# A change to a kernel

A Trainium2 kernel in raw Bass. Each change is traced through the code before it is run; then its result is given, and at the end why.

## The inputs

From the reference program:

~~~python
kernel_name = 'mk_gnn_resnorm_d4_gnn_r8_47f09b'
~~~

The reference program's inputs, by name, type and shape:

~~~text
x: float32 [6250, 128]
src: int32 [100000]
dst: int32 [100000]
edge_attr_64: float32 [100000, 64]
edge_weight: float32 [100000]
L0_gnn_w1: float32 [128, 128]
L0_gnn_b1: float32 [128]
L0_gnn_w2: float32 [128, 128]
L0_gnn_b2: float32 [128]
L1_gnn_hyperedge_weight: float32 [2500]
L1_gnn_W: float32 [128, 128]
L1_gnn_b: float32 [128]
L3_gnn_Wh_w: float32 [64, 128]
L3_gnn_Wh_b: float32 [128]
L3_gnn_Wn_w: float32 [256, 128]
L3_gnn_Wn_b: float32 [128]
L3_gnn_w_e: float32 [128, 1]
L3_gnn_ft_w: float32 [128, 128]
L3_gnn_ft_b: float32 [128]
~~~

## The kernel

This version passes the check below. Parts that the changes do not touch are left out, as marked.

~~~python
import concourse.bass as bass
from concourse import mybir
from contextlib import ExitStack, contextmanager
FP32 = mybir.dt.float32
BF16 = mybir.dt.bfloat16
I32 = mybir.dt.int32
ALU = mybir.AluOpType
ACT = mybir.ActivationFunctionType
AX = mybir.AxisListType
P = 128
N, D = 6250, 128
E, DE = 100000, 64
M = 2500
NB = -(-N // P)
NP = NB * P
U = 16
HALF = U // 2
NI = -(-E // (P * U))
NT = NI * U
FULL = E // P
REST = E - FULL * P
CH = -(-NT // P)
WIN = P
PARK = NP
AW = NP + WIN
U3 = 32
BT = -(-(FULL + 1 + NB) // U3) * U3
ROW = DE + 4
MB = -(-M // P)
MH = M - (MB - 1) * P
# ... lines 31 to 34 left out
G = 4
RG = U // G
NG = NT // G
META = 4
assert NT % G == 0 and BT % META == 0
assert Q3 == 2 * G and U3 // G % RG == 0
assert NI == NB
class Names:
    pass
@contextmanager
def phase(nc, name, semaphores):
    made, S = [], {}
    for s in semaphores.split():
        base, _, n = s.partition("*")
        got = [nc.alloc_semaphore(f"{name}_{base}{k if n else ''}") for k in range(int(n or 1))]
        made += got
        S[base] = got if n else got[0]
    with nc.Block() as block:
        yield S, block
    nc.clear_and_free_semaphores(made)
    nc.all_engine_barrier()
def hold(eng, sem, value):
    eng.wait_ge(sem, value)
    eng.nop(nofuse=True)
def chain(eng, sem):
    count = [0]
    def step(ins):
        count[0] += 1
        ins.then_inc(sem, 1)
        eng.wait_ge(sem, count[0])
    return step
def window_starts(nc, engine, m, at, count):
    return nc.values_load_multi_w_load_instructions(m.startI[0:1, bass.ds(at, count)], engines=[engine], min_val=0, max_val=PARK,
                                                    skip_runtime_bounds_check_because="clamped to PARK")[1]
def node_view(dram, rows, width=D):
    return dram[0:rows, :].rearrange("(b p) d -> p b d", p=P)
def prepare(nc, m, a):
    nat = m.scratch
    w3 = CH * P
    natI = [nat[:, k * w3:(k + 1) * w3].bitcast(I32).rearrange("p (c e) -> p c e", e=P) for k in range(2)]
    natF = [nat[:, (2 + k) * w3:(3 + k) * w3].rearrange("p (c e) -> p c e", e=P) for k in range(3)]
    with phase(nc, "prepare", "filled loaded_edges loaded_x loaded_w iota dve hw_row consts nat transposed evacuated "
                              "diag replicated rep_used span_ready wT wT_used prefilled fill hist_ready "
                              "hist_used degree root scaled stored") as (S, block):
        FT = (CH - 1) * P
        LT = FULL - FT
        @block.sync
        def _(sp):
            sp.wait_ge(S["filled"], 6)
            for k, e in enumerate((a.src, a.dst)):
                sp.dma_start(natI[k][:, 0:CH - 1, :], e[0:FT * P].rearrange("(c p e) -> p c e", p=P, e=P)).then_inc(S["loaded_edges"], 16)
                sp.dma_start(natI[k][0:LT, CH - 1, :], e[FT * P:FULL * P].rearrange("(p e) -> p e", e=P)).then_inc(S["loaded_edges"], 16)
                sp.dma_start(natI[k][LT:LT + 1, CH - 1, 0:REST], e[FULL * P:E].rearrange("(p e) -> p e", p=1)).then_inc(S["loaded_edges"], 16)
            e = a.ew
            sp.dma_start(natF[2][:, 0:CH - 1, :], e[0:FT * P].rearrange("(c p e) -> p c e", p=P, e=P)).then_inc(S["loaded_edges"], 16)
            sp.dma_start(natF[2][0:LT, CH - 1, :], e[FT * P:FULL * P].rearrange("(p e) -> p e", e=P)).then_inc(S["loaded_edges"], 16)
# ... lines 91 to 103 left out
            sp.dma_start(m.hwn[:, 0:MB - 1], a.hw[0:(MB - 1) * P].rearrange("(b p) -> p b", p=P)).then_inc(S["loaded_w"], 16)
            sp.dma_start(m.hwn[0:MH, MB - 1:MB], a.hw[(MB - 1) * P:M].rearrange("(p o) -> p o", o=1)).then_inc(S["loaded_w"], 16)
# ... lines 106 to 115 left out
        def _(act):
            act.dma_start(m.side[:, 0:M], a.hw.rearrange("(o n) -> o n", o=1).broadcast_to([P, M])).then_inc(S["hw_row"], 16)
# ... lines 118 to 124 left out
        def _(pool):
            nc.gpsimd.iota(m.iotaI[:, :], pattern=[[1, P]], base=0, channel_multiplier=0).then_inc(S["iota"], 1)
            nc.gpsimd.iota(m.pidxI[:, :], pattern=[[0, 1]], base=0, channel_multiplier=1).then_inc(S["iota"], 1)
            nc.gpsimd.iota(m.tI[:, :], pattern=[[1, BT]], base=0, channel_multiplier=0).then_inc(S["iota"], 1)
# ... lines 129 to 134 left out
        def _(v):
# ... lines 136 to 143 left out
            step(V.memset(m.ones[:, :], 1.0))
            step(V.memset(m.zerob[:, :], 0.0))
            step(V.memset(m.zerof[:, :], 0.0))
            step(V.memset(m.lasthe[:, :], float(M - 1)))
            v.wait_ge(S["iota"], 3)
            step(V.tensor_copy(m.iota[:, :], m.iotaI[:, :]))
            step(V.tensor_copy(m.iotab[:, :], m.iotaI[:, :]))
            step(V.tensor_copy(m.pidx[:, :], m.pidxI[:, :]))
            step(V.tensor_scalar(m.ident[:, :], m.iota[:, :], m.pidx[:, 0:1], None, ALU.is_equal))
            step(V.tensor_copy(m.identb[:, :], m.ident[:, :]))
            V.tensor_scalar(m.tri[:, :], m.iota[:, :], m.pidx[:, 0:1], None, ALU.is_gt).then_inc(S["consts"], 1)
# ... lines 155 to 158 left out
            step(V.tensor_reduce(m.tmin[:, :], natF[1], AX.X, ALU.min))
            real = natI[0].bitcast(FP32)
            step(V.scalar_tensor_tensor(real, natF[1], PAD, natF[1], ALU.is_lt, ALU.mult))
            step(V.tensor_reduce(m.tmax[:, :], real, AX.X, ALU.max))
            V.tensor_scalar(m.tmin[:, :], m.tmin[:, :], float(PARK), None, ALU.min).then_inc(S["span_ready"], 1)
            v.wait_ge(S["span_ready"], 1)
            for n in range(3 * CH):
                k, c = n // CH, n % CH
                w = min(P, NT - c * P)
                v.wait_ge(S["transposed"], n + 1)
                V.tensor_copy((m.src, m.dst, m.ew)[k][:, c * P:c * P + w], m.ps[:, n % 4, 0:w]).then_inc(S["evacuated"], 1)
            for n in range(2 * CH):
                c, top = n // 2, n % 2
                w = min(P, NT - c * P)
                if n >= 2:
                    v.wait_ge(S["replicated"], n - 1)
                V.tensor_scalar(m.oh[:, n % 2, :], m.ident[:, :], (m.tmin, m.tmax)[top][:, c:c + 1], None, ALU.mult).then_inc(S["diag"], 1)
                v.wait_ge(S["replicated"], n + 1)
                four = m.ps[:, n % 4, 0:w].rearrange("p (t g) -> p t g", g=G)
                V.tensor_reduce((m.gstart, m.glast)[top][:, c * (P // G):c * (P // G) + w // G], four, AX.X,
                                (ALU.min, ALU.max)[top]).then_inc(S["rep_used"], 1)
            v.wait_ge(S["rep_used"], 2 * CH)
            step(V.tensor_tensor(m.glast[0:1, :], m.glast[0:1, :], m.gstart[0:1, :], ALU.subtract))
            step(V.tensor_reduce(m.small[0:1, 0:1], m.glast[0:1, :], AX.X, ALU.max))
# ... lines 183 to 185 left out
            row = m.tabs[0:1, 0:NG]
            step(V.tensor_copy(m.tF[:, :], m.tI[:, :]))
            step(V.tensor_scalar(row, m.gstart[0:1, :], float(M), None, ALU.is_lt))
            step(V.tensor_tensor(row, row, m.tF[0:1, 0:NG], ALU.mult))
            step(V.tensor_reduce(m.small[0:1, 1:2], row, AX.X, ALU.max))
            step(V.tensor_scalar(m.small[0:1, 1:2], m.small[0:1, 1:2], float(U // G), None, ALU.add))
            step(V.tensor_copy(m.smallI[0:1, 1:2], m.small[0:1, 1:2]))
            step(V.tensor_scalar(m.smallI[0:1, 1:2], m.smallI[0:1, 1:2], 2, None, ALU.arith_shift_right))
            for idx, hi, lo in ((m.dst, m.dhi, m.dlo), (m.src, m.shi, m.slo)):
                step(V.tensor_copy(m.wide, idx[:, 0:NT]))
                step(V.tensor_scalar(m.wide, m.wide, 7, None, ALU.arith_shift_right))
                step(V.tensor_copy(hi, m.wide))
                step(V.scalar_tensor_tensor(lo, hi, -float(P), idx[:, 0:NT], ALU.mult, ALU.add))
            step(V.memset(m.shi[:, FULL + 1:NT], 999.0))
# ... lines 200 to 202 left out
            step(V.tensor_copy(m.side[:, M:AW], m.side[:, M - 1:M].to_broadcast([P, AW - M])))
            with v.Fori(0, NI) as i:
                for h in range(2):
                    v.wait_ge(S["hist_used"], i * 2 + h + 1)
                    cols = bass.ds(i * U + h * HALF, HALF)
                    V.tensor_tensor(m.ohhi[:, h * HALF:(h + 1) * HALF, :],
                                    m.dhi[:, cols].unsqueeze(2).to_broadcast([P, HALF, NB]),
                                    m.iota[:, 0:NB].unsqueeze(1).to_broadcast([P, HALF, NB]), ALU.is_equal).then_inc(S["hist_ready"], 1)
                    for k in range(HALF):
                        V.tensor_scalar(m.ohlo[:, h * HALF + k, :], m.iotab[:, :], m.dlo[:, bass.ds(i * U + h * HALF + k, 1)],
# ... lines 213 to 219 left out
            V.tensor_tensor(m.t[:, :, :], m.x[:, :, :], m.dinv[:, :].unsqueeze(2).to_broadcast([P, NB, D]), ALU.mult).then_inc(S["scaled"], 1)
        @block.tensor
        def _(pe):
            T = nc.tensor
# ... lines 224 to 226 left out
            for n in range(3 * CH):
                k, c = n // CH, n % CH
                w = min(P, NT - c * P)
                if n >= 4:
                    pe.wait_ge(S["evacuated"], n - 3)
                T.transpose(m.ps[:, n % 4, 0:w], natF[k][0:w, c, :], m.ident[0:w, 0:w]).then_inc(S["transposed"], 1)
            pe.wait_ge(S["loaded_w"], 16 * 17)
            for k, src in enumerate((m.w1, m.w2, m.W)):
                T.transpose(m.ps[:, 4 + k, 0:P], src[:, :], m.ident[:, :]).then_inc(S["wT"], 1)
            for n in range(2 * CH):
                w = min(P, NT - n // 2 * P)
                pe.wait_ge(S["diag"], n + 1)
                pe.wait_ge(S["evacuated"], 3 * CH)
                if n >= 4:
                    pe.wait_ge(S["rep_used"], n - 3)
                T.matmul(m.ps[:, n % 4, 0:w], m.ones[:, :], m.oh[:, n % 2, 0:w], start=True, stop=True).then_inc(S["replicated"], 1)
            T.matmul(m.ps[:, 7, 0:NB], m.zerob[:, :], m.zerob[:, 0:NB], start=True, stop=False)
            with pe.Fori(0, NI) as i:
                for h in range(2):
                    for k in range(HALF):
                        pe.wait_ge(S["hist_ready"], i * 2 * (HALF + 1) + h * (HALF + 1) + k + 2)
                        last = T.matmul(m.ps[:, 7, 0:NB], m.ohlo[:, h * HALF + k, :], m.ohhi[:, h * HALF + k, :],
                                        start=False, stop=False)
                    last.then_inc(S["hist_used"], 1)
            T.matmul(m.ps[:, 7, 0:NB], m.zerob[:, :], m.zerob[:, 0:NB], start=False, stop=True).then_inc(S["hist_used"], 1)
def aggregate(nc, m, a, name, table, idx, dst_order, iters, weight=None, side=None, last_he=False, meta=None):
    off, NQ = m.off, U // G
    g = m.gather[:, 0:U * D].rearrange("p (t d) -> p t d", d=D)
    with phase(nc, name, f"landed*{U} idx_ready used onehot added round dve side picked reg meta") as (S, block):
        def iterations(eng):
            if isinstance(iters, int):
                return iters
            return eng.value_load(iters, min_val=1, max_val=NI if dst_order else BT // U)
        def loops(eng, body, head=None):
            def bases(i, n, made):
                body(eng.snap(i * U), eng.snap(n), eng.snap(n * U), i, eng.snap(made))
            if not dst_order:
                if head:
                    head(None, None)
                with eng.Fori(0, iterations(eng)) as i:
                    bases(i, i, i * NQ)
                return
            R, I = eng.value_load(m.smallI[0:1, 0:1], min_val=1, max_val=NB + 1), iterations(eng)
            with eng.Fori(0, R) as r:
                if head:
                    head(r, r * I)
                with eng.Fori(0, I) as i:
                    bases(i, r * I + i, (r * I + i + r) * NQ)
# ... lines 275 to 283 left out
        def _(act):
            def body(t0, n, nt, i, made):
                for q in range(NQ):
                    cols, here = bass.ds(t0 + G * q, G), slice(G * q, G * q + G)
                    act.wait_ge(S["used"], n * NQ + q + 1)
                    if last_he:
                        nc.scalar.activation(m.clampf[:, here], idx[:, cols], ACT.Relu, scale=-1.0, bias=m.lasthe[:, 0:1]).then_inc(S["reg"], 1)
                        act.wait_ge(S["reg"], n * NQ + q + 1)
                        nc.scalar.activation(m.idx[:, here], m.clampf[:, here], ACT.Identity, scale=-1.0,
                                             bias=m.lasthe[:, 0:1]).then_inc(S["idx_ready"], 1)
                    else:
                        nc.scalar.copy(m.idx[:, here], idx[:, cols]).then_inc(S["idx_ready"], 1)
            loops(act, body)
        @block.gpsimd
        def _(pool):
            def body(t0, n, nt, i, made):
                for q in range(NQ):
                    hold(pool, S["idx_ready"], n * NQ + q + 1)
                    for k in range(G * q, G * q + G):
                        nc.gpsimd.indirect_dma_start(g[:, k, :], None, table,
                                                     bass.IndirectOffsetOnAxis(m.idx[:, k:k + 1], 0)).then_inc(S["landed"][k], 16)
            loops(pool, body)
        @block.tensor
        def _(pe):
            pe.sem_inc(S["used"], NQ)
            def body(t0, n, nt, i, made):
                for k in range(U):
                    q, e = k // G, k % G
                    if e == 0:
                        pe.wait_ge(S["onehot"], made + q + 1)
                        if dst_order:
                            pe.wait_ge(S["added"], n * NQ + q + 1)
                        else:
# ... lines 317 to 323 stand in the diff
                        last.then_inc(S["used"], 1)
            loops(pe, body)
        @block.vector
        def _(v):
            V = nc.vector
# ... lines 329 to 334 stand in the diff
                step(V.memset(m.shift[:, :], 0.0))
                step(V.memset(off[:, NT:NT + U], 0.0))
# ... lines 337 to 343 stand in the diff
                    k = bass.ds(t0 + G * q + e, 1)
                    last = V.tensor_scalar(m.oh[:, G * q + e, :], m.iota[:, :], off[:, k], weight[:, k], ALU.is_equal, ALU.mult)
                last.then_inc(S["onehot"], 1)
            def head(r, n):
                if dst_order:
                    gs = m.glast[:, :]
                    V.tensor_scalar(gs, m.gstart[:, :], m.shift[:, 0:1], float(PARK), ALU.add, ALU.min).then_inc(S["round"], 1)
                    v.wait_ge(S["round"], r * 4 + 1)
                    V.tensor_copy(m.startI[0:1, 0:NG], gs[0:1, :]).then_inc(S["round"], 1)
                    V.tensor_tensor(off[:, 0:NT].rearrange("p (t g) -> p t g", g=G), m.dst[:, 0:NT].rearrange("p (t g) -> p t g", g=G),
                                    gs.unsqueeze(2).to_broadcast([P, NG, G]), ALU.subtract).then_inc(S["round"], 1)
                    V.tensor_scalar(m.shift[:, :], m.shift[:, :], float(WIN), None, ALU.add).then_inc(S["round"], 1)
                    hold(v, S["round"], r * 4 + 4)
                for q in range(NQ):
                    if dst_order:
                        v.wait_ge(S["used"], n * NQ + q + 1)
                    onehots(0, q)
            def body(t0, n, nt, i, made):
                if dst_order:
                    start = window_starts(nc, mybir.EngineType.DVE, m, i * NQ, NQ)
                else:
                    start = window_starts(nc, mybir.EngineType.DVE, m, t0, U)
                if side:
                    for q in range(NQ):
                        side.quarter(v, n, q, start[q], made, S)
                for q in range(NQ):
                    v.wait_ge(S["used"], n * NQ + q + 1 + NQ)
                    onehots(t0 + U, q)
# ... lines 372 to 378 stand in the diff
                        w = m.agg[:, bass.ds(start[G * q + e], WIN)]
                        V.tensor_tensor(w, w, m.ps[:, q, e * P:(e + 1) * P], ALU.add).then_inc(S["added"], 1)
                if side:
                    side.iteration(v, i, t0, n, nt, S)
            loops(v, body, head)
# ... lines 384 to 391 stand in the diff
        V.tensor_tensor(m.junk[:, :, :], m.oh[:, G * q:G * q + G, :],
                        m.side[:, bass.ds(start, WIN)].unsqueeze(1).to_broadcast([P, G, WIN]), ALU.mult).then_inc(S["picked"], 1)
        v.wait_ge(S["picked"], n * 2 * NQ + 2 * q + 1)
        V.tensor_reduce(m.picked[:, G * q:G * q + G], m.junk[:, :, :], AX.X, ALU.add).then_inc(S["picked"], 1)
        v.wait_ge(S["picked"], n * 2 * NQ + 2 * q + 2)
    def iteration(self, v, i, t0, n, nt, S):
        m, V = self.m, self.nc.vector
        V.tensor_scalar(m.tabs[:, 0:NT], m.shi, m.iota[:, bass.ds(i, 1)], None, ALU.is_equal, ALU.add,
                        accum_out=m.cnt[:, bass.ds(i, 1)]).then_inc(S["side"], 1)
        cols = bass.ds(t0, U)
        V.tensor_tensor(m.hwe[:, cols], m.hwe[:, cols], m.picked[:, :], ALU.add).then_inc(S["side"], 1)
        v.wait_ge(S["side"], n * 2 + 2)
class BucketRanks:
    def __init__(self, nc, m):
        self.nc, self.m = nc, m
    def before(self, v, step, S):
        step(self.nc.vector.memset(self.m.rank[:, :], 0.0))
    def quarter(self, v, n, q, start, made, S):
        pass
    def iteration(self, v, i, t0, n, nt, S):
        m, V = self.m, self.nc.vector
        mask, cum = m.tabs[:, 0:NT], m.cum
        b = bass.ds(i, 1)
        V.tensor_scalar(mask, m.shi, m.iota[:, b], None, ALU.is_equal).then_inc(S["side"], 1)
        v.wait_ge(S["side"], n * 3 + 1)
        V.tensor_tensor_scan(cum, m.ones[:, 0:1].to_broadcast([P, NT]), mask, m.first[:, b], ALU.mult, ALU.add).then_inc(S["side"], 1)
        hold(v, S["side"], n * 3 + 2)
        V.copy_predicated(m.rank[:, 0:NT], mask.bitcast(I32), cum).then_inc(S["side"], 1)
        v.wait_ge(S["side"], n * 3 + 3)
def bucket_starts(nc, m):
    with phase(nc, "starts", "dve cnt_in_psum ends ends_in_psum") as (S, block):
        @block.vector
        def _(v):
            V, step = nc.vector, chain(v, S["dve"])
            v.wait_ge(S["cnt_in_psum"], 2)
            step(V.tensor_copy(m.bI[:, :], m.ps[:, 0, 0:NB]))
            step(V.tensor_scalar(m.bF[:, :], m.bI[:, :], float(P - 1), None, ALU.add))
            step(V.tensor_copy(m.bI[:, :], m.bF[:, :]))
            step(V.tensor_scalar(m.bI[:, :], m.bI[:, :], 7, None, ALU.arith_shift_right))
            step(V.tensor_copy(m.bF[:, :], m.bI[:, :]))
            step(V.tensor_tensor_scan(m.ends[:, :], m.ones[:, 0:1].to_broadcast([P, NB]), m.bF[:, :], 0.0, ALU.mult, ALU.add))
            step(V.tensor_tensor(m.bF[:, :], m.ends[:, :], m.bF[:, :], ALU.subtract))
            step(V.tensor_scalar(m.bF[:, :], m.bF[:, :], float(P), -1.0, ALU.mult, ALU.add))
            step(V.tensor_tensor(m.first[:, :], m.bF[:, :], m.ps[:, 1, 0:NB], ALU.add))
            for col, u, sh in ((2, U, 4), (3, U3, 5)):
                step(V.tensor_scalar(m.small[0:1, col:col + 1], m.ends[0:1, NB - 1:NB], float(u - 1), None, ALU.add))
                step(V.tensor_copy(m.smallI[0:1, col:col + 1], m.small[0:1, col:col + 1]))
                step(V.tensor_scalar(m.smallI[0:1, col:col + 1], m.smallI[0:1, col:col + 1], sh, None, ALU.arith_shift_right))
# ... lines 440 to 443 left out
        def _(pe):
            nc.tensor.matmul(m.ps[:, 0, 0:NB], m.ones[:, :], m.cnt[:, :], start=True, stop=True).then_inc(S["cnt_in_psum"], 1)
# ... lines 446 to 448 left out
def bucket_edges(nc, m, a):
    NQ, QT = 4, U // 4
    lo = m.gather[:, 0:U * P].rearrange("p (t n) -> p t n", n=P)
    hi = m.cumhi
    with phase(nc, "bucket", f"attr*{NQ} meta*{NQ} idx_ready scattered*{U} ready used_half weighed dve degree root started") as (S, block):
# ... lines 454 to 456 left out
        def _(sp):
            def quarter(i, q):
                t0 = 4 * q
                sp.dma_start(m.erow[:, t0:t0 + QT, 0:DE],
                             a.attr[bass.ds((i * U + t0) * P, QT * P), :].rearrange("(t p) d -> p t d", p=P)).then_inc(S["attr"][q], 16)
            for q in range(NQ):
                quarter(0, q)
            with sp.Fori(1, NI - 1) as i:
                for q in range(NQ):
                    for k in range(QT * q, QT * q + QT):
                        hold(sp, S["scattered"][k], i * 16)
                    quarter(i, q)
            i = NI - 1
            for q in range(NQ):
                for k in range(QT * q, QT * q + QT):
                    hold(sp, S["scattered"][k], i * 16)
# ... lines 473 to 479 left out
        def _(act):
            def body(i, tiles):
                for h in range(2):
# ... lines 483 to 486 left out
                    nc.scalar.copy(m.idx[:, h * HALF:(h + 1) * HALF], m.rank[:, bass.ds(i * U + h * HALF, HALF)]).then_inc(S["idx_ready"], 1)
                    for q in (2 * h, 2 * h + 1):
                        w = min(QT, tiles - q * QT)
                        c4, r4 = bass.ds(i * U + q * QT, w), m.erow[:, QT * q:QT * q + w, :]
# ... lines 491 to 500 left out
        def _(pool):
            def scatter(k, n):
                nc.gpsimd.indirect_dma_start(a.bucketed, bass.IndirectOffsetOnAxis(m.idx[0:n, k:k + 1], 0), m.erow[0:n, k, :],
                                             None).then_inc(S["scattered"][k], 16)
            with pool.Fori(0, NI - 1) as i:
                for q in range(NQ):
                    hold(pool, S["idx_ready"], i * 2 + q // 2 + 1)
                    hold(pool, S["attr"][q], i * 16 + 16)
                    hold(pool, S["meta"][q], i * 3 + 3)
# ... lines 510 to 513 left out
            for q in range(NQ):
# ... lines 515 to 521 left out
        def _(v):
            V, step = nc.vector, chain(v, S["dve"])
            v.sem_inc(S["used_half"], 2)
            with v.Fori(0, NI) as i:
                for h in range(2):
                    v.wait_ge(S["used_half"], i * 2 + h + 1)
                    cols = bass.ds(i * U + h * HALF, HALF)
                    hh = hi[:, h * HALF:(h + 1) * HALF, :]
                    V.tensor_tensor(hh, m.shi[:, cols].unsqueeze(2).to_broadcast([P, HALF, NB]),
                                    m.iota[:, 0:NB].unsqueeze(1).to_broadcast([P, HALF, NB]), ALU.is_equal).then_inc(S["weighed"], 1)
                    v.wait_ge(S["weighed"], i * 2 + h + 1)
                    V.tensor_tensor(hh, hh, m.hwe[:, cols].unsqueeze(2).to_broadcast([P, HALF, NB]), ALU.mult).then_inc(S["ready"], 1)
                    for k in range(HALF):
                        V.tensor_scalar(lo[:, h * HALF + k, :], m.iota[:, :], m.slo[:, bass.ds(i * U + h * HALF + k, 1)],
# ... lines 536 to 541 left out
        def _(pe):
            nc.tensor.matmul(m.ps[:, 7, 0:NB], m.zerof[:, :], m.zerof[:, 0:NB], start=True, stop=False).then_inc(S["started"], 1)
            with pe.Fori(0, NI) as i:
                for h in range(2):
                    for k in range(HALF):
                        pe.wait_ge(S["ready"], i * 2 * (HALF + 1) + h * (HALF + 1) + k + 2)
                        last = nc.tensor.matmul(m.ps[:, 7, 0:NB], lo[:, h * HALF + k, :], hi[:, h * HALF + k, :],
                                                start=False, stop=False)
                    last.then_inc(S["used_half"], 1)
# ... lines 551 to 553 left out
def bcast(cols):
    return cols.unsqueeze(2).to_broadcast([P, cols.shape[1], D])
def agg_blocks(nc, m, name, blocks, ub, rhs, use, after, store, clear=True, extra=None):
    slots = m.gather[:, 0:ub * P].rearrange("p (j n) -> p j n", n=P)
    with phase(nc, name, "slot in_psum emptied dve done stored cleared") as (S, block):
        @block.scalar
        def _(act):
            with act.Fori(0, blocks // ub) as i:
                for j in range(ub):
                    act.wait_ge(S["in_psum"], i * ub + j + 1)
                    nc.scalar.copy(slots[:, j, :], m.agg[:, bass.ds((i * ub + j) * P, P)]).then_inc(S["slot"], 1)
# ... lines 565 to 598 left out
def row_blocks(nc, m, name, rows, rhs, width, use, before, after, hidden=None):
    v3 = lambda k: m.gather[:, k * UB * P:(k + 1) * UB * P].rearrange("p (j n) -> p j n", n=P)
    row, col, hid = v3(0), v3(1), v3(2)
    with phase(nc, name, "rows_ok row turned col hid_psum hid out emptied_t emptied_h emptied dve") as (S, block):
# ... lines 603 to 605 left out
        def _(act):
            act.wait_ge(S["rows_ok"], 1)
            with act.Fori(0, NB // UB) as i:
                for j in range(UB):
                    act.wait_ge(S["turned"], i * UB + j + 1)
                    nc.scalar.copy(row[:, j, :], rows[:, bass.ds(i * UB + j, 1), :].rearrange("p o d -> p (o d)")).then_inc(S["row"], 1)
# ... lines 612 to 654 left out
def layernorm(nc, m, name, store, before=None, after=None):
    sq = m.gather[:, 0:NB * D].rearrange("p (b d) -> p b d", d=D)
    halves = (slice(0, NB // 2), slice(NB // 2, NB))
    with phase(nc, name, "dve centered squared var root done stored") as (S, block):
        @block.vector
        def _(v):
# ... lines 661 to 664 left out
            step(V.tensor_reduce(mean, m.x[:, :, :], AX.X, ALU.add))
            step(V.tensor_scalar(mean, mean, 1.0 / D, None, ALU.mult))
            for h in halves:
                V.tensor_tensor(m.x[:, h, :], m.x[:, h, :], bcast(mean[:, h]), ALU.subtract).then_inc(S["centered"], 1)
            for k, h in enumerate(halves):
                v.wait_ge(S["squared"], k + 1)
                step(V.tensor_reduce(rstd[:, h], sq[:, h, :], AX.X, ALU.add))
            V.tensor_scalar(rstd[:, :], rstd[:, :], 1.0 / D, 1e-5, ALU.mult, ALU.add).then_inc(S["var"], 1)
# ... lines 673 to 675 left out
            step(V.tensor_tensor(m.x[:, :, :], m.x[:, :, :], bcast(rstd[:, :]), ALU.mult))
# ... lines 677 to 693 left out
def windows_of_buckets(nc, m):
    with phase(nc, "windows", "dve cmp in_psum") as (S, block):
        @block.vector
        def _(v):
            V, step = nc.vector, chain(v, S["dve"])
            V.tensor_scalar(m.tabs[0:NB, :], m.tF[0:NB, :], m.endp[0:NB, 0:1], None, ALU.is_ge).then_inc(S["cmp"], 1)
            v.wait_ge(S["in_psum"], 2)
            for k in range(2):
                step(V.tensor_scalar(m.start[:, k * (BT // 2):(k + 1) * (BT // 2)], m.ps[:, k, 0:BT // 2], float(P), None, ALU.mult))
# ... lines 703 to 710 left out
        def _(pe):
            pe.wait_ge(S["cmp"], 1)
            for k in range(2):
                nc.tensor.matmul(m.ps[:, k, 0:BT // 2], m.ones[0:NB, :], m.tabs[0:NB, k * (BT // 2):(k + 1) * (BT // 2)],
                                 start=True, stop=True).then_inc(S["in_psum"], 1)
def attend(nc, m, a):
    J = U3 // G
    C = U3 // Q3
# ... lines 719 to 722 left out
    with phase(nc, "attend", f"rows*{RG} landed*{J} idx_ready used now turned copied onehot hidden summed scored "
                             "max_in max_turned max_new max_spread max_set negated expd z weights added masked fell distance reset") as (S, block):
# ... lines 725 to 736 left out
        def _(sp):
            def body(i, slots, exists):
                n0 = snap(sp, i * J)
                for s in slots:
                    if not (isinstance(i, int) and s < RG):
                        hold(sp, S["turned"], n0 + (s - RG + 1))
                    k = s % RG * G
                    sp.dma_start(attr[:, k:k + G, :],
                                 a.bucketed[bass.ds((i * U3 + s * G) * P, G * P), 0:DE].rearrange("(t p) d -> p t d", p=P)).then_inc(S["rows"][s % RG], 16)
            run(sp, body, 0)
        @block.gpsimd
        def _(pool):
            def body(i, slots, exists):
                n0 = snap(pool, i * J)
                for s in slots:
                    hold(pool, S["idx_ready"], n0 + (s + 1))
                    if not isinstance(i, int):
                        hold(pool, S["used"], n0 + (s - J + 1))
                    for k in range(G * s, G * s + G):
                        nc.gpsimd.indirect_dma_start(g[:, k, :], None, a.table2,
                                                     bass.IndirectOffsetOnAxis(m.idx[:, k:k + 1], 0)).then_inc(S["landed"][s], 16)
            run(pool, body, 0)
        @block.scalar
        def _(act):
            A = nc.scalar
            def cast(j, tile):
                A.copy(m.idx[:, j * G:(j + 1) * G], m.dst[:, bass.ds(tile, G)]).then_inc(S["idx_ready"], 1)
            for j in range(J):
                cast(j, j * G)
            def body(i, slots, exists):
                n0, q0 = snap(act, i * J), snap(act, i * C)
                t0 = snap(act, i * U3)
                for s in slots:
                    if exists(s):
                        reached(act, S["weights"], n0 + (s - J + 1))
                        A.copy(m.now[:, s * G:(s + 1) * G], m.off[:, bass.ds(t0 + s * G, G)]).then_inc(S["now"], 1)
# ... lines 773 to 777 left out
                        reached(act, S["onehot"], n0 + s)
                        for e in range(G):
                            last = A.activation(m.junk[:, e, :], m.iota[:, :], ACT.Square, scale=-1.0, bias=m.now[:, s * G + e:s * G + e + 1])
                        last.then_inc(S["distance"], 1)
                        act.wait_ge(S["distance"], n0 + (s + 1))
                        reached(act, S["turned"], n0 + (s - 2 + 1))
                        A.activation(m.ohb[:, G * h:G * h + G, :], m.junk[:, 0:G, :], ACT.Relu, scale=-1.0, bias=m.ones[:, 0:1]).then_inc(S["onehot"], 1)
# ... lines 785 to 801 left out
        def _(pe):
            T = nc.tensor
            def body(i, slots, exists):
                n0, q0 = snap(pe, i * J), snap(pe, i * C)
                t0, c0, a0, r0 = snap(pe, i * U3), snap(pe, i * 2 * J), snap(pe, i * G * J), snap(pe, i * (J // RG) * 16)
                for s in slots:
                    if exists(s):
                        h = s % 2
                        hold(pe, S["rows"][s % RG], r0 + (s // RG + 1) * 16)
                        pe.wait_ge(S["onehot"], n0 + (s + 1))
                        if not (isinstance(i, int) and s < 2):
                            hold(pe, S["copied"], c0 + 2 * (s - 2 + 1))
# ... lines 814 to 816 left out
                        for e in range(G):
                            last = T.transpose(m.psb[:, h, (4 + e) * P:(5 + e) * P], m.ohb[:, G * h + e, :], m.identb[:, :])
                        last.then_inc(S["turned"], 1)
# ... lines 820 to 824 left out
                    if exists(r):
                        h = r % 2
                        start = window_starts(nc, mybir.EngineType.PE, m, t0 + r * G, G)
                        pe.wait_ge(S["copied"], c0 + 2 * (r + 1))
                        reached(pe, S["summed"], n0 + (r - 2 + 1))
                        for e in range(G):
                            out = m.ps[:, 2 + h, e * P:(e + 1) * P]
                            T.matmul(out, m.eT[:, 2 * h + e // 2, :], m.Wh[:, e % 2, :], start=True, stop=False)
                            last = T.matmul(out, m.ohT[:, G * h + e, :], m.side[:, bass.ds(start[e], P)], start=False, stop=True)
                        last.then_inc(S["hidden"], 1)
                    if s % 2 and exists(s - 3):
                        pe.wait_ge(S["max_new"], q0 + (q + 1))
                        T.matmul(m.ps[:, 7, 0:1], m.ones[0:1, :], m.mnew[0:1, 0:1], start=True, stop=True).then_inc(S["max_spread"], 1)
                    r = s - 4
                    if exists(r):
                        h = r % 2
                        pe.wait_ge(S["weights"], n0 + (r + 1))
                        reached(pe, S["added"], a0 + G * (r - 2 + 1))
                        for e in range(G):
                            last = T.matmul(m.ps[:, 4 + h, e * P:(e + 1) * P], g[:, r % J * G + e, 0:D], m.oh[:, G * h + e, :], start=True, stop=True)
                        last.then_inc(S["used"], 1)
            run(pe, body, 4)
        @block.vector
        def _(v):
# ... lines 849 to 852 left out
            def body(i, slots, exists):
                n0, q0, q2 = snap(v, i * J), snap(v, i * C), snap(v, i * 2 * C)
                t0, a0, l0 = snap(v, i * U3), snap(v, i * G * J), snap(v, i * 16 * G)
                for s in slots:
                    q = (s - 4) // 2
                    if s % 2 == 0 and exists(s - 4):
                        v.wait_ge(S["max_turned"], q0 + (q + 1))
                        V.tensor_reduce(m.mnew[0:1, 1:2], m.ps[0:1, 6, 0:P], AX.X, ALU.max).then_inc(S["max_set"], 1)
# ... lines 861 to 863 left out
                    if exists(r):
                        h, q5 = r % 2, r // 2
                        v.wait_ge(S["expd"], q2 + 2 * (q5 + 1))
                        if r % 2 == 0:
                            reached(v, S["z"], q0 + q5)
                            k = q5 % C
                            V.tensor_scalar(m.z[:, 0:1], m.z[:, 0:1], m.c[:, k:k + 1], m.zq[:, k % 2:k % 2 + 1], ALU.mult, ALU.add).then_inc(S["z"], 1)
                        reached(v, S["used"], n0 + (r - 2 + 1))
                        for e in range(G):
                            k = r % J * G + e
                            last = V.tensor_scalar(m.oh[:, G * h + e, :], m.iota[:, :], m.now[:, k:k + 1], m.p[:, k:k + 1], ALU.is_equal, ALU.mult)
                        last.then_inc(S["weights"], 1)
                    r6 = s - 6
                    if exists(r6):
                        start = window_starts(nc, mybir.EngineType.DVE, m, t0 + r6 * G, G)
                        v.wait_ge(S["used"], n0 + (r6 + 1))
                    def add(e):
                        if exists(r6):
                            reached(v, S["added"], a0 + (r6 * G + e))
                            w, ps = m.agg[:, bass.ds(start[e], WIN)], m.ps[:, 4 + r6 % 2, e * P:(e + 1) * P]
                            if r6 % 2 == 0 and e == 0:
                                k = r6 // 2 % C
                                V.scalar_tensor_tensor(w, w, m.c[:, k:k + 1], ps, ALU.mult, ALU.add).then_inc(S["added"], 1)
                            else:
                                V.tensor_tensor(w, w, ps, ALU.add).then_inc(S["added"], 1)
# ... lines 889 to 899 left out
                    if s % 2 == 0 and exists(s - 4):
# ... lines 901 to 903 left out
                        V.tensor_copy(m.hist[:, bass.ds(q0 + q, 1)], m.ps[:, 7, 0:1])
                        V.tensor_scalar(m.negm[:, 0:1], m.ps[:, 7, 0:1], -1.0, None, ALU.mult).then_inc(S["negated"], 1)
# ... lines 906 to 908 left out
                    if s % 2 and exists(s - 3):
                        k = q % C
                        v.wait_ge(S["now"], n0 + (s - 2 + 1))
                        V.tensor_scalar(m.valid[:, 0:Q3], m.now[:, k * Q3:(k + 1) * Q3], 0.0, LOW, ALU.is_lt, ALU.mult).then_inc(S["masked"], 1)
                    add(2)
                    if exists(r):
                        v.wait_ge(S["summed"], n0 + (r + 1))
                        for e in range(G):
                            k = r % J * G + e
                            last = V.scalar_tensor_tensor(m.hid[:, G * h + e, :], m.hid[:, G * h + e, :], 0.0, m.bias[:, 5, :], ALU.max, ALU.mult,
                                                          accum_out=m.sc[:, k:k + 1])
                        last.then_inc(S["scored"], 1)
                    add(3)
                    if s % 2 and exists(s - 3):
                        cols = slice(q % C * Q3, (q % C + 1) * Q3)
                        v.wait_ge(S["scored"], n0 + (s - 2 + 1))
                        v.wait_ge(S["masked"], q2 + (2 * q + 1))
                        V.tensor_tensor(m.sc[:, cols], m.sc[:, cols], m.valid[:, 0:Q3], ALU.add).then_inc(S["masked"], 1)
                        v.wait_ge(S["masked"], q2 + (2 * q + 2))
                        V.tensor_reduce(m.mx[:, :], m.sc[:, cols], AX.X, ALU.max).then_inc(S["max_in"], 1)
            run(v, body, 6)
def gnn_kernel(nc, x, src, dst, attr, ew, w1, b1, w2, b2, hw, W, b, Wh, bh, Wn, bn, we, ft, ftb, out):
    with ExitStack() as ctx, nc.allow_non_contiguous_dma(reason="2400 hyperedge weights"):
# ... lines 932 to 934 left out
        a.x, a.src, a.dst, a.attr, a.ew, a.hw = x, src, dst, attr, ew, hw
# ... lines 936 to 942 left out
        m.agg, m.side = sb("agg", [P, AW]), sb("side_rows", [P, AW])
# ... lines 944 to 946 left out
        m.wide = up[:, 0:NT].bitcast(I32)
        m.dhi, m.dlo, m.cum = up[:, NT:2 * NT], up[:, 2 * NT:3 * NT], up[:, 3 * NT:4 * NT]
        m.shi, m.slo = up[:, 5 * CH * P:5 * CH * P + NT], up[:, 5 * CH * P + NT:5 * CH * P + 2 * NT]
# ... lines 950 to 955 left out
        m.src, m.dst, m.ew = sb("src_t", [P, NT]), sb("dst_t", [P, BX]), sb("ew_t", [P, BT + U])
        m.off, m.start, m.rank = sb("off_t", [P, BT + U]), sb("start_t", [P, BT]), sb("rank_t", [P, NT])
        m.hwe = sb("hwe_t", [P, NT])
        m.tabs = sb("tabs", [P, BT])
# ... lines 960 to 964 left out
        m.meta = m.side[:, 0:3 * BT].rearrange("p (t d) -> p t d", d=3)
        m.gstart, m.glast = sb("group_start", [P, NG]), sb("group_last", [P, NG])
        m.oh = sb("onehots", [P, U, P])
        m.junk = sb("junk", [P, 4, P])
        m.picked = sb("picked", [P, U])
        m.iotaI, m.pidxI = sb("iota_i", [P, P], I32), sb("pidx_i", [P, 1], I32)
        m.iota, m.iotab, m.pidx = sb("iota", [P, P]), sb("iota_b", [P, P], BF16), sb("pidx", [P, 1])
        m.ident, m.identb, m.tri, m.ones = sb("ident", [P, P]), sb("ident_b", [P, P], BF16), sb("tri", [P, P]), sb("ones", [P, P])
# ... lines 973 to 979 left out
        m.dinv, m.deg, m.de, m.dv, m.cnt, m.first, m.ends, m.bF, m.rstd, m.fac = (
            nb(n) for n in ("dinv", "deg", "de", "dv", "cnt", "first", "ends", "bF", "rstd", "fac"))
# ... lines 982 to 994 left out
        m.ps = ctx.enter_context(nc.psum_tensor("ps", [P, 8, 512], FP32))
        m.psb = m.ps[:, :, :].bitcast(BF16)
        V = nc.vector
        blk = lambda t, i: t[:, bass.ds(i, 1), :].rearrange("p o d -> p (o d)")
        prepare(nc, m, a)
        edges = dict(table=a.table, dst_order=True)
        aggregate(nc, m, a, "hop1", idx=m.src, iters=NI, side=HyperedgeWeights(nc, m), **edges)
# ... lines 1002 to 1004 left out
        def hop1(v, step):
            t, x = m.t[:, :, :], m.x[:, :, :]
            step(V.tensor_tensor(t, t, bcast(m.dinv[:, :]), ALU.mult))
            step(V.tensor_tensor(t, t, x, ALU.add))
            step(V.tensor_scalar(m.bF[:, :], m.dinv[:, :], 0.5, None, ALU.mult))
            step(V.tensor_tensor(t, t, bcast(m.bF[:, :]), ALU.mult))
        agg_blocks(nc, m, "hop1_out", NB, UB, None, add_self, hop1, [(node_view(a.table, NP), m.t[:, :, :])])
        aggregate(nc, m, a, "hop2", idx=m.src, iters=NI, side=BucketRanks(nc, m), **edges)
        bucket_edges(nc, m, a)
        def hop2(v, step):
            t, x = m.t[:, :, :], m.x[:, :, :]
            step(V.tensor_tensor(t, t, bcast(m.dinv[:, :]), ALU.mult))
            step(V.tensor_tensor(t, t, x, ALU.add))
            step(V.tensor_scalar(t, t, 0.5, 0.0, ALU.mult, ALU.max))
        agg_blocks(nc, m, "hop2_out", NB, UB, None, add_self, hop2, None)
        row_blocks(nc, m, "mlp", m.t, m.w2T[:, :], D,
                   use=lambda v, i, ps: V.tensor_tensor(blk(m.x, i), blk(m.x, i), ps, ALU.add),
                   before=lambda v, step: None,
                   after=lambda v, step: step(V.tensor_tensor(m.x[:, :, :], m.x[:, :, :],
                                              m.bias[:, 0:1, :].to_broadcast([P, NB, D]), ALU.add)),
                   hidden=(m.w1T, m.b1))
        def scale_dv(v, step):
            step(V.tensor_tensor(m.t[:, :, :], m.x[:, :, :], bcast(m.dv[:, :]), ALU.mult))
        layernorm(nc, m, "norm0", [(node_view(a.table, NP), m.t[:, :, :])], after=scale_dv)
        aggregate(nc, m, a, "hyperedges", idx=m.src, iters=m.smallI[0:1, 1:2], meta=m.meta, **edges)
        def he_weight(v, step):
            n = (MB, 1)
            step(V.reciprocal(m.bF[:, 0:MB], m.de[:, 0:MB]))
            step(V.tensor_tensor(m.bF[:, 0:MB], m.bF[:, 0:MB], m.hwn[:, :], ALU.mult))
            step(V.tensor_tensor(m.t[:, 0:MB, :], m.t[:, 0:MB, :], bcast(m.bF[:, 0:MB]), ALU.mult))
# ... lines 1035 to 1038 left out
        aggregate(nc, m, a, "members", table=a.table, idx=m.dst, dst_order=False, iters=groups, last_he=True)
        def add_bias(v, step):
            step(V.tensor_tensor(m.x[:, :, :], m.x[:, :, :], m.bias[:, 1:2, :].to_broadcast([P, NB, D]), ALU.add))
        agg_blocks(nc, m, "members_out", NB, UB, m.WT,
                   lambda v, i, ps: V.scalar_tensor_tensor(blk(m.x, i), ps, m.dv[:, bass.ds(i, 1)], blk(m.x, i), ALU.mult, ALU.add),
                   add_bias, None)
        layernorm(nc, m, "norm1", [(node_view(a.table, NP), m.x[:, :, :])])
        aggregate(nc, m, a, "light", table=a.table, idx=m.dst, dst_order=False, iters=groups, weight=m.ew)
        agg_blocks(nc, m, "light_out", NB, UB, None,
                   lambda v, i, ps: V.scalar_tensor_tensor(blk(m.t, i), ps, 3.0, blk(m.x, i), ALU.mult, ALU.add),
                   lambda v, step: step(V.scalar_tensor_tensor(m.x[:, :, :].rearrange("p b d -> p (b d)"),
                                        m.t[:, :, :].rearrange("p b d -> p (b d)"), 0.25,
                                        m.x[:, :, :].rearrange("p b d -> p (b d)"), ALU.mult, ALU.add)), None)
        layernorm(nc, m, "norm2", [(node_view(a.table2[:, 0:D], NP), m.x[:, :, :])])
        def pq(v, i, ps):
            V.tensor_copy(m.side[:, bass.ds(i * P, P)], ps[:, 0:D])
            return V.tensor_copy(blk(m.t, i), ps[:, D:2 * D])
        def pq_bias(v, step):
            pn = m.side[:, 0:NP].rearrange("p (b d) -> p b d", d=D)
            for k in (2, 3):
                step(V.tensor_tensor(pn, pn, m.bias[:, k:k + 1, :].to_broadcast([P, NB, D]), ALU.add))
# ... lines 1060 to 1063 left out
        agg_blocks(nc, m, "attend_out", NB, UB, None,
                   lambda v, i, ps: V.scalar_tensor_tensor(blk(m.t, i), ps, m.fac[:, bass.ds(i, 1)], blk(m.x, i), ALU.mult, ALU.add),
                   lambda v, step: None, None, clear=False)
        def last(v, step):
            step(V.tensor_tensor(m.x[:, :, :], m.x[:, :, :], m.t[:, :, :], ALU.add))
            step(V.tensor_tensor(m.x[:, :, :], m.x[:, :, :], m.bias[:, 4:5, :].to_broadcast([P, NB, D]), ALU.add))
        row_blocks(nc, m, "ft", m.t, m.ft[:, :], D,
                   lambda v, i, ps: V.tensor_tensor(blk(m.x, i), blk(m.x, i), ps, ALU.add), lambda v, step: None, last)
# ... lines 1072 to 1078 left out
def softmax_factors(nc, m):
    NQ = BT // Q3
    with phase(nc, "factors", "dve z_in_psum dif expd diag fac_psum") as (S, block):
        @block.vector
        def _(v):
            V, step = nc.vector, chain(v, S["dve"])
            mask = m.tabs[0:NB, 0:NQ]
            h = m.tabs[0:NB, NQ:2 * NQ]
            step(V.tensor_scalar(mask, m.tF[0:NB, 0:NQ], float(Q3), m.endp[0:NB, 0:1], ALU.mult, ALU.is_lt))
            step(V.tensor_tensor(h, m.hist[0:NB, :], mask, ALU.mult))
            step(V.tensor_scalar(mask, mask, -1.0, -LOW, ALU.add, ALU.mult))
            step(V.tensor_tensor(h, h, mask, ALU.add))
            step(V.tensor_reduce(m.small[0:NB, 5:6], h, AX.X, ALU.max))
            V.tensor_tensor(m.small[0:NB, 5:6], m.small[0:NB, 5:6], m.mrep[0:NB, 0:1], ALU.subtract).then_inc(S["dif"], 1)
            v.wait_ge(S["expd"], 1)
            V.tensor_scalar(m.oh[0:NB, 0, 0:NB], m.ident[0:NB, 0:NB], m.small[0:NB, 6:7], None, ALU.mult).then_inc(S["diag"], 1)
# ... lines 1095 to 1097 left out
            step(V.tensor_scalar(m.fac[:, :], m.ps[:, 1, 0:NB], m.small[:, 7:8], -1.0, ALU.mult, ALU.mult))
# ... lines 1099 to 1103 left out
        def _(pe):
            nc.tensor.matmul(m.ps[:, 0, 0:1], m.ones[:, :], m.z[:, 0:1], start=True, stop=True).then_inc(S["z_in_psum"], 1)
            pe.wait_ge(S["diag"], 1)
            nc.tensor.matmul(m.ps[:, 1, 0:NB], m.ones[0:NB, :], m.oh[0:NB, 0, 0:NB], start=True, stop=True).then_inc(S["fac_psum"], 1)
# ... lines 1108 to 1126 left out
~~~

## The check

Each version is built for the chip and then run in the instruction-level simulator with its race detector on. The run must end, and the outputs must be finite and agree with the reference within bounds. A version can fail by a data race, a semaphore race, a deadlock, NaN or inf, wrong values, a read of memory that it has not written, or a refusal by the build. The simulator fills memory that was never written with NaN and refuses most reads of bytes that still belong to an earlier tile. The race detector takes semaphore waits and drains, with what follows from them, as order. Queue order serves between TensorE's matmuls and transposes, except in the row-tile case below; on another engine it does not order a compute instruction's write after an earlier compute instruction's read, whatever the distance. It also counts as data races, when nothing orders them, two engines on one PSUM bank and 32-partition quadrant, reads included; two matmuls from different row tiles of one tiling mode into one bank and quadrant; and two Pool instructions in which different Q7 cores both read or both write the same 16 partitions, the cores being counted from each operand's start partition. A wait on an engine's compute instruction covers its earlier compute instructions. Most reads of SBUF or PSUM bytes last written under another tensor's name are refused, padding included.

## Change 1, to the kernel above

~~~diff
--- before.py
+++ after.py
@@ -317,7 +317,7 @@
                             pe.wait_ge(S["added"], nt + G * q + G)
                     pe.wait_ge(S["landed"][k], nt + 16)
                     if dst_order:
-                        last = nc.tensor.matmul(m.ps[:, q, 0:P], g[:, k, :], m.oh[:, k, :], start=e == 0, stop=e == G - 1)
+                        last = nc.tensor.matmul(m.ps[:, 0, q * P:(q + 1) * P], g[:, k, :], m.oh[:, k, :], start=e == 0, stop=e == G - 1)
                     else:
                         last = nc.tensor.matmul(m.ps[:, q, e * P:(e + 1) * P], g[:, k, :], m.oh[:, k, :], start=True, stop=True)
                     if e == G - 1:
@@ -329,6 +329,7 @@
             a0 = NQ if dst_order else U
             v.sem_inc(S["added"], a0)
             step = chain(v, S["dve"])
+            step(V.tensor_copy(m.ps[:, 7, 0:P], m.iota[:, :]))
             if side:
                 side.before(v, step, S)
             if dst_order:
@@ -337,7 +338,7 @@
             def onehots(t0, q):
                 here = m.oh[:, G * q:G * q + G, :]
                 if weight is None:
-                    V.tensor_tensor(here, m.iota[:, :].unsqueeze(1).to_broadcast([P, G, P]),
+                    V.tensor_tensor(here, m.ps[:, 7, 0:P].unsqueeze(1).to_broadcast([P, G, P]),
                                     off[:, bass.ds(t0 + G * q, G)].unsqueeze(2).to_broadcast([P, G, P]), ALU.is_equal).then_inc(S["onehot"], 1)
                     return
                 for e in range(G):
@@ -372,7 +373,7 @@
                     if dst_order:
                         v.wait_ge(S["added"], n * NQ + q + a0)
                         w = m.agg[:, bass.ds(start[q], WIN)]
-                        V.tensor_tensor(w, w, m.ps[:, q, 0:P], ALU.add).then_inc(S["added"], 1)
+                        V.tensor_tensor(w, w, m.ps[:, 0, q * P:(q + 1) * P], ALU.add).then_inc(S["added"], 1)
                         continue
                     for e in range(G):
                         v.wait_ge(S["added"], nt + G * q + e + a0)
@@ -384,8 +385,16 @@
 class HyperedgeWeights:
     def __init__(self, nc, m):
         self.nc, self.m = nc, m
+        self.cols = M + WIN
+        self.hw = m.ps[:, 1:7, :].rearrange("p b n -> p (b n)")[:, 0:self.cols]
+        self.at = m.startI[:, NG:2 * NG]
     def before(self, v, step, S):
-        pass
+        m, V = self.m, self.nc.vector
+        step(V.tensor_scalar(self.at[0:1, :], m.gstart[0:1, :], float(M), None, ALU.min))
+        hold(v, S["dve"], 1)
+        for k in range(0, self.cols, 512):
+            w = min(512, self.cols - k)
+            step(V.tensor_copy(self.hw[:, k:k + w], m.side[:, k:k + w]))
     def quarter(self, v, n, q, start, made, S):
         m, V, NQ = self.m, self.nc.vector, U // G
         v.wait_ge(S["onehot"], made + q + 1)
~~~

### Trace

1. The hunks, in order.
 - PE, `dst_order` branch: the output moves from `m.ps[:, q, 0:P]` (banks 0 to 3) to `m.ps[:, 0, q * P:(q + 1) * P]` (bank 0, four column strips).
 - DVE prologue of `aggregate`: a new `step` copies `m.iota` into bank 7, columns 0 to 127. Semaphore `dve` is involved.
 - `onehots`, unweighted: the first input becomes `m.ps[:, 7, 0:P]`, broadcast over G.
 - DVE add, `dst_order`: the read moves to the same strip of bank 0.
 - `HyperedgeWeights`: new `self.cols`, `self.hw` (banks 1 to 6), `self.at` (`m.startI[:, NG:2*NG]`); `before` writes both. The printed part of `quarter` still reads `m.side`.

2. Constants. N=6250 gives NB=49, NP=6272, AW=6400. NI = ceil(100000/2048) = 49, NT=784, NG=196. FULL=781, BT=ceil(831/32)*32=832. U=16, G=4, NQ=4, P=128. One bank holds 512 fp32, and four strips of 128 fill bank 0 exactly, so no matmul crosses a bank.

3. Accumulation in bank 0. Could `start=e == 0` of quarter 1 destroy quarter 0's sum? The Trainium skill's PSUM page says that a `first_mm` matmul clears the written bits of the whole 2 KiB bank over the written quadrants, not the data. PE goes through k = 0..15 in order, so quarter 0's four matmuls are all issued before quarter 1's first, and matmuls complete in program order. Quarter 0 has no further accumulation when its bits are cleared, and its data stay. Numerically the groups do not disturb each other; this closes.

4. Bank sharing between PE and DVE. With four strips in one bank, is DVE's read of strip q ordered against PE's write of strip q+1? PE's waits before quarter q in the `dst_order` branch are `pe.wait_ge(S["onehot"], made + q + 1)`, `pe.wait_ge(S["added"], n * NQ + q + 1)`, and `pe.wait_ge(S["landed"][k], nt + 16)` per tile. DVE starts with `v.sem_inc(S["added"], a0)`, a0 = 4.

 Trip n=0, r=0: `head` makes four one-hot groups, so `onehot` reaches 4 without any matmul of this trip. PE needs `onehot` >= 1, 2, 3, 4 and `added` >= 1, 2, 3, 4 for quarters 0 to 3. The initial 4 meets every one of the latter. Only the gathers remain.

 DVE for q=0: `v.wait_ge(S["used"], n * NQ + q + 1 + NQ)` asks for `used` >= 5. PE's own `pe.sem_inc(S["used"], NQ)` gives 4, and quarter 0's last matmul gives the fifth. DVE then makes next-trip one-hots for quarter 0, waits `added` >= 0 + 0 + 4, already true, and reads bank 0, columns 0 to 127. PE meanwhile may be at quarter 1, writing bank 0, columns 128 to 255. No PE wait for quarter 1 names add 0, and DVE's wait names quarter 0 only.

5. Could the gathers order it indirectly? ACT prepares the indices of (n, q) after `act.wait_ge(S["used"], n * NQ + q + 1)`, for n=0, q=1 `used` >= 2, met by the initial 4. Pool follows `idx_ready`, and the gather's `landed` follows Pool. None passes through `added`. So quarter 1's gather may have landed long before add 0, and no chain leads from add 0 to quarter 1's matmuls.

 Could side work help? `side.quarter` waits on `onehot`, and runs on DVE before the add loop. It delays the reads; it gives PE nothing to wait for.

6. Middle trip n=20 in round 0: PE quarter 2 needs `added` >= 83, which with the initial 4 means 79 adds, through (19, 2). It needs `onehot` >= 80+3, made in trip 19. DVE's add of (20, 1) waits `used` >= 86, meaning PE quarter (20, 1) is finished. Matmuls of (20, 2) and add (20, 1) are again unordered. Last trip n=48: quarter 3 needs `added` >= 196, that is add (47, 3); add (48, 2) waits only for PE quarter (48, 2). The same pair is open. Before the change the strips lay in banks q and q+1, so those same waits sufficed.

7. Does the pair count as a conflict? Both touch all 128 partitions of bank 0, different columns. The skill's PSUM page states that different addresses in the same bank and quadrant still collide, TensorE write against VectorE read among the pairs. The check counts two engines on one PSUM bank and quadrant, reads included. This is a data race, present from the first hop.

8. Bank 7 copy. Is the copy written before its first read, under the same tensor? `step` waits on its own completion before going on; the first reads come later, in `head`. PE in `aggregate` writes bank 0 (`dst_order`) or banks 0 to 3, never bank 7. Bank 7's histogram group in `prepare` belongs to a phase that ends in `nc.all_engine_barrier()`. VectorE may write 4-byte data to PSUM, and `onehots` has only one PSUM tensor input, `off` being SBUF. `iota` is exact in fp32. Closed.

9. `HyperedgeWeights.before`. `cols` = 2500 + 128 = 2628, within 6 * 512 = 3072. Pieces start at 0, 512, ..., 2560; the last is 68 wide, and none crosses a bank. The source `m.side[:, 0:2628]` is covered by the `hw_row` DMA (0 to 2499) and the copy into `M:AW` in `prepare`. Banks 1 to 6 meet no PE write in a `dst_order` phase now. Closed.

10. `self.at`: columns 196 to 391 of `startI`. Its allocation is left out; `window_starts(..., t0, U)` in the other order reaches past NT - U, so it is at least several hundred columns wide. `head` writes columns 0 to 195 only, so they do not overlap. `gstart` was built in `prepare`. `hold(v, S["dve"], 1)` asks for less than the count already reached (2) and cannot block. Closed.

11. Weighing. The new copies are legal, ordered and mostly unused. The deciding fault is the merge of four quarters into bank 0 with the waits left per quarter: add (n, q) and the matmuls of (n, q+1) have no order on any schedule, from trip 0 of "hop1". No hang is added, since no existing wait changed and the new ones on `dve` cannot block, and the build has nothing visible to refuse. The forecast is a data race, a PSUM bank conflict in bank 0 between TensorE and VectorE.

Verdict before the run: it fails with a data race (chance of passing: 3 in 100).

### Result

The version failed with a data race.

~~~text
PsumBankConflict: PSUM bank conflict (core 0): DVE READ(ps) and the earlier PE WRITE(ps) both use PSUM bank 0, partitions 0-31, and nothing orders them: the earlier instruction is PE instruction #838 and engine DVE is only synchronized with PE instructions through #828.
Prior Instruction I-1250 :  PE Matmult wait:S[hop1_landed13]>=R[PE_tmp_1247] out=[dt.float32@ps_set+384:[[4096, 128], [1, 128]]] in=[dt.float32@onehots_set+1664:[[2048, 128], [1, 128]], dt.float32@gathered_set+1664:[[8192, 128], [1, 128]]] start_tensor_calc=False stop_tensor_calc=False tile_size=(128, 128) tile_position=(0, 0) 
Current Instruction I-1564 : DVE TensorTensor out=[dt.float32@agg_set:R[DVE_tmp_1571][[6400, 128], [1, 128]]] in=[dt.float32@agg_set:R[DVE_tmp_1567][[6400, 128], [1, 128]], dt.float32@ps_set:[[4096, 128], [1, 128]]] op=AluOpType.add  update:S[hop1_added]++1
~~~

## Trying a fix

Steps 4 to 6 found it. PE #838, waiting on `hop1_landed13`, writes `ps+384`, strip 3 of bank 0; the DVE add reads strip 0, ordered only through PE #828. PE must wait for every earlier add; banks 1 to 7 are taken.

~~~diff
--- before.py
+++ after.py
@@ -313,5 +313,5 @@
                         pe.wait_ge(S["onehot"], made + q + 1)
                         if dst_order:
-                            pe.wait_ge(S["added"], n * NQ + q + 1)
+                            pe.wait_ge(S["added"], n * NQ + q + NQ)
                         else:
                             pe.wait_ge(S["added"], nt + G * q + G)
~~~

With the initial 4, the new count means n * NQ + q adds, through the quarter just before, so no read of bank 0 is left open. The add of (n, q) needs only `used` of (n, q), and its one-hots come from the trip before or from `head`, so no cycle forms; at n=0, q=0 the initial 4 suffices. Left-out lines and a later fault hidden behind this one are the remaining risk. Chance of passing: 88 in 100.

The patched version passed the check.

The run confirms the cure: PE's wait now counts every earlier add; the patched version was not run on a chip. It gives up overlap of a quarter's matmuls with the preceding add. "banks 1 to 7 are taken" holds in "hop1"; elsewhere nothing printed in `aggregate` fills banks 1 to 6 in `dst_order`. The 68-column last piece leaves room in bank 6 for `m.iota`, which would free bank 7. The printed `quarter` still reads `m.side`.

## Why change 1 failed

The deciding rule is in the message and on the Trainium skill's PSUM page: two engines on one bank and 32-partition quadrant conflict even at disjoint columns. Before the change each quarter had its own bank, `m.ps[:, q, 0:P]`, so the four free credits of `a0 = NQ` were right.

A run on a chip would be harmed if the accesses overlap: the page measured error 1004 and wrong read data for a TensorE write against a VectorE read. The failing version was not run on a chip.

The trace in hindsight. Step 4 decided it, with the initial `added` of 4 and the wait for `used` >= 5; step 5 shut the gather route. The counts of step 6 recompute. The trace used the neighbouring quarter, while the message names quarter 3 against add 0; both come from the same four credits. Step 10's bound on `startI` rests on a left-out allocation, inferred from other reads. The first result settles the ordering doubt of steps 4 and 5, and the question of step 7 whether the pair counts, but it stopped at the first conflict. The patched version ran to the end and passed with the copies into banks 1 to 7 and `self.at` in place, which bears out steps 8 to 10. The trace named no second fault, and none showed.

To carry over. When accumulators that had a PSUM bank each are packed into one bank, recount the initial credits of the semaphore that frees them against the counts the producer waits for: the lead that the two leave the producer must not exceed what the separate banks allow, since disjoint columns of one bank and 32-partition quadrant give no protection between any two of TensorE, VectorE and ScalarE. With a single bank left, and the accumulators on the same quadrants, the producer has to wait for every earlier read.
